# A change to a kernel

A Trainium2 kernel in raw Bass. Each change is traced through the code before it is run; then its result is given, and at the end why.

## The inputs

The reference program's inputs, by name, type and shape:

~~~text
x: float32 [5000, 128]
src: int32 [85000]
dst: int32 [85000]
L0_gnn_W: float32 [128, 128]
L0_gnn_b: float32 [128]
L1_gnn_W_edge: float32 [128, 256]
L1_gnn_W_node: float32 [128, 128]
L1_gnn_b_node: float32 [128]
L2_gnn_W1: float32 [128, 128]
L2_gnn_a_src1: float32 [16, 8]
L2_gnn_a_dst1: float32 [16, 8]
L2_gnn_b1: float32 [128]
L2_gnn_W2: float32 [128, 128]
L2_gnn_a_src2: float32 [16, 8]
L2_gnn_a_dst2: float32 [16, 8]
L2_gnn_b2: float32 [128]
L3_gnn_Wq: float32 [128, 128]
L3_gnn_bq: float32 [128]
L3_gnn_Wk: float32 [128, 128]
L3_gnn_bk: float32 [128]
L3_gnn_Wv: float32 [128, 128]
L3_gnn_bv: float32 [128]
L3_gnn_Wskip: float32 [128, 128]
L3_gnn_bskip: float32 [128]
~~~

## The kernel

This version passes the check below. Parts that the changes do not touch are left out, as marked.

~~~python
from contextlib import ExitStack
import concourse.bass as bass
from concourse import mybir
F32 = mybir.dt.float32
BF16 = mybir.dt.bfloat16
I32 = mybir.dt.int32
ALU = mybir.AluOpType
ACT = mybir.ActivationFunctionType
AX = mybir.AxisListType
P = 128
G = 8
RING = 4
H = 2
SLOTS = 8
# ... lines 15 to 18 left out
class Count:
    def __init__(self, sem, per=1, by=1):
        self.sem, self.per, self.by, self.base = sem, per, by, 0
    def __call__(self, r, k=None):
        return self.sem, (r * self.per + (self.per if k is None else k + 1)) * self.by + self.base
    def close(self, rounds):
        self.base += rounds * self.per * self.by
class Place:
# ... lines 27 to 29 left out
    def plus(self, d):
        at = self.k + d
        return Place(self.i + at // RING, at % RING, self.g + d, self.n)
    def has(self, d):
        return not isinstance(self.g, int) or 0 <= self.g + d < self.n
def sweep(eng, n, turn, early=0, late=0, tail=0):
# ... lines 36 to 44 left out
def program(nc, x, src, dst, w0, b0, w_edge, w_node, b_node, w1, as1, ad1, b1, w2, as2, ad2, b2,
            wq, bq, wk, bk, wv, bv, wskip, bskip, out):
    N, D = x.shape
    E = src.shape[0]
    T = -(-E // P)
    NB = -(-N // P)
    NP = NB * P
    STEPS = T + NB - 1
    NG = -(-STEPS // G)
    SC = -(-(NG * G) // P)
    SP_ = SC * P
    NT = -(-T // G)
    FULL, REST = N // P, N % P
    UNITS = NB // H
    HEADS1, HEADS3 = as1.shape[0], 2
    Q_SCALE = float(D // HEADS3) ** -0.5
    DH = D + HEADS1
    PLACES, STRIDE, BANK = 9, 170, 512
# ... lines 63 to 70 left out
    src_steps = nc.dram_tensor("src_steps", [P, SP_], I32, kind="Internal").ap()
# ... lines 72 to 74 left out
    with ctx:
        def sb(name, shape, dt=F32):
            return ctx.enter_context(nc.sbuf_tensor(name, shape, dt))
        def sem(name):
            return ctx.enter_context(nc.semaphore(name))
        X = sb("X", [P, NB, D])
# ... lines 81 to 87 left out
        srcT = sb("srcT", [P, SP_], I32)
# ... lines 89 to 96 left out
        ident = sb("ident", [P, P])
        identb = sb("identb", [P, P], BF16)
        stageD = sb("stageD", [P, 2, G, 3 * HEADS1], BF16)
        zerob = sb("zerob", [1, 512], BF16)
        rows_of_edges = sb("rows_of_edges", [P, RING * G * 2 * D + HEADS1 + G * D])
        flatG = rows_of_edges[:, 0:RING * G * 2 * D]
        GT = flatG.rearrange("p (r g w) -> p r g w", r=RING, g=G)
        prod = rows_of_edges[:, RING * G * 2 * D + HEADS1:].rearrange("p (g e) -> p g e", g=G)
        slots_of_steps = sb("slots_of_steps", [1, SP_], I32)
        tiles_needed = sb("tiles_needed", [1, NG * 2 + 1], I32)
        tiles_over = sb("tiles_over", [1, NT - RING], I32)
# ... lines 108 to 111 left out
        srcI = sb("srcI", [P, RING, G], I32)
        O = sb("O", [P, 2, G, P])
        Ob = sb("Ob", [P, RING, G, P], BF16)
        Ot = sb("Ot", [P, RING, G, P], BF16)
# ... lines 116 to 122 stand in the diff
        lastmax1 = sb("lastmax1", [P, 2, G, HEADS1 + 1])
        lastmax2 = sb("lastmax2", [P, 2, G, HEADS1 + 1], BF16)
        tmax = sb("tmax", [P, 2, G * HEADS1])
        pen = sb("pen", [P, 2, G])
# ... lines 127 to 136 left out
        psDS = ctx.enter_context(nc.psum_tensor("psDS", [P, 3 * BANK], F32))
        psD = psDS[:, 0:2 * BANK].rearrange("p (g e) -> p g e", g=G)
        psS = psDS[:, 2 * BANK:3 * BANK]
        psA = ctx.enter_context(nc.psum_tensor("psA", [P, G, 256], F32))
# ... lines 141 to 149 stand in the diff
            return ap.rearrange("p g (h c) -> p g h c", h=h)
        def at_block(t, b, w):
            return t[:, bass.ds(b, 1), 0:w].rearrange("p o w -> p (o w)")
        apart_sem = sem("apart")
# ... lines 154 to 156 left out
        def loaded(eng, which, table, g, n, most, of=None, for_waits=False):
            if (eng.engine, which) not in reg_sets:
                reg_sets[eng.engine, which] = [eng.alloc_register(f"{which}_{j}") for j in range(n)]
            regs = reg_sets[eng.engine, which]
            eng.load(regs, table[0:1, bass.ds(g * (of or n), n)])
            if for_waits:
                if (eng.engine, which, "held") not in reg_sets:
                    reg_sets[eng.engine, which, "held"] = [eng.alloc_register(f"{which}_held_{j}") for j in range(n)]
                held = reg_sets[eng.engine, which, "held"]
                for r, to in zip(regs, held):
                    eng.reg_alu(to, r, 0, ALU.max)
                regs = held
# ... lines 169 to 180 stand in the diff
        ring_hot = [Count(sem(f"hot{r}"), 1, 16) for r in range(RING)]
        ring_hotT = [Count(sem(f"hotT{r}"), 1, 16) for r in range(RING)]
        iota_laid = sem("iota_laid")
        ring_first = [Count(sem(f"first{r}"), 1, 16) for r in range(RING)]
        whole, whole_exp = Count(sem("whole"), 8), Count(sem("whole_exp"), 2)
# ... lines 186 to 216 left out
        rows = [flatG[:, i * SP_:(i + 1) * SP_].rearrange("p (c e) -> p c e", c=SC) for i in range(8)]
# ... lines 218 to 228 left out
        with nc.Block() as block:
# ... lines 230 to 259 left out
            def _(eng):
# ... lines 261 to 267 left out
                eng.memset(ident[:, :], 0.0).then_inc(c_sem, 1)
# ... lines 269 to 284 left out
            def _(eng):
                eng.wait_ge(c_sem, 15)
                eng.tensor_copy(iota, iota_i).then_inc(c_sem, 1)
                eng.tensor_copy(identb[:, :], ident[:, :]).then_inc(c_sem, 1)
# ... lines 289 to 296 left out
                for k in range(4):
                    eng.tensor_scalar(adiag[:, k, :], hmask[:, :], acol[:, k:k + 1], None, ALU.mult).then_inc(c_sem, 1)
# ... lines 299 to 311 left out
        with nc.Block() as block:
# ... lines 313 to 406 left out
            def _(eng):
# ... lines 408 to 415 left out
                eng.dma_start(src_steps.rearrange("p (c s) -> p c s", c=SC), tile_rows).then_inc(first_stored, 16)
# ... lines 417 to 431 left out
            def _(eng):
# ... lines 433 to 460 left out
                eng.wait_ge(prepared, marks["slots out"])
# ... lines 462 to 474 left out
        slots = [slice(r * H, (r + 1) * H) for r in range(SLOTS)]
# ... lines 476 to 483 left out
        class Unit:
# ... lines 485 to 494 left out
            def at(self, t):
# ... lines 496 to 526 left out
        def store_nodes(eng, u, table):
# ... lines 528 to 530 left out
            eng.dma_start(to[:, :, 0:D], n.at(selfX)).then_inc(rows_stored.sem, 16)
            eng.dma_start(to[:, :, D:DH], n.at(nodeS)).then_inc(rows_stored.sem, 16)
# ... lines 533 to 549 left out
        def norm_scale(eng, n):
# ... lines 551 to 553 left out
            eng.scalar_tensor_tensor(out=n.st[0][:, 0:H].unsqueeze(2), in0=n.moments[:, :, 0:1], scalar=-1.0,
                                     in1=n.st[1][:, 0:H].unsqueeze(2), op0=ALU.mult, op1=ALU.mult).then_inc(shifted.sem, 1)
# ... lines 556 to 562 left out
        def copy_turned(eng, n, after, c):
            eng.wait_ge(*after(n.u))
            eng.copy(n.YT, n.turned).then_inc(c.sem, 1)
        def close(counts, rounds):
            for c in counts:
                c.close(rounds)
# ... lines 569 to 597 left out
        def own_shares(eng, n, eps, op):
            if H * n.u % G:
                return
            of, to = (t[:, H * n.u:H * n.u + G] for t in (deg, share))
# ... lines 602 to 612 left out
        class SumToMlp:
# ... lines 614 to 637 left out
            def scalar(self, eng, unit):
                if n := unit(7):
                    eng.wait_ge(*made2(n.u))
                    eng.copy(n.Y, n.ps[:, :, 0:D]).then_inc(kept.sem, 1)
# ... lines 642 to 667 left out
        class MlpToGat:
# ... lines 669 to 672 left out
            def vector(self, eng, unit):
                if n := unit(1):
# ... lines 675 to 683 left out
                    eng.scalar_tensor_tensor(out=n.at(X), in0=n.Y, scalar=0.0, in1=n.at(X), op0=ALU.max,
                                             op1=ALU.add).then_inc(xnew.sem, 1)
# ... lines 686 to 726 left out
        def gat_rows(eng, n):
            eng.wait_ge(*made2(n.u))
            eng.copy(n.at(nodeMS[:, :, :, :].rearrange("p b k h -> p b (k h)")), n.ps[:, :, D:D + 2 * HEADS1])
            eng.copy(n.at(selfX), n.ps[:, :, 0:D]).then_inc(kept.sem, 1)
        gat_counts = (flip2, lhs2, made2, kept)
        def weighted_mean(eng, n, h, op, eps):
            c = D // h
            of = n.at(acc)[:, :, 0:D + h].rearrange("p g (h c) -> p g h c", h=h)
            den = n.st[0][:, 0:H * h].rearrange("p (g h) -> p g h", h=h)
            eng.tensor_scalar(den.unsqueeze(3), of[:, :, :, c:c + 1], eps, None, op).then_inc(own.sem, 1)
# ... lines 737 to 739 left out
            eng.tensor_tensor(heads(n.Y, h), of[:, :, :, 0:c], wide(den, c), ALU.mult).then_inc(mean.sem, 1)
# ... lines 741 to 751 left out
        def shares_early_2(eng):
# ... lines 753 to 755 left out
            eng.wait_ge(*added(NG - 3))
            eng.tensor_tensor(s.unsqueeze(3), w, m.unsqueeze(3), ALU.mult).then_inc(early.sem, 1)
            eng.wait_ge(*early(0, 3))
            eng.wait_ge(*early_exp(0, 1))
            eng.tensor_tensor(s, s, own_s, ALU.add).then_inc(early.sem, 1)
            eng.wait_ge(*early(0, 4))
            eng.tensor_scalar(s, s, SOFTMAX_EPS, None, ALU.add).then_inc(early.sem, 1)
# ... lines 763 to 766 left out
        def shares_early_4(eng):
            s, m, own_s = (t[:, early_blocks, :] for t in (shares, nodeM, nodeS))
            eng.wait_ge(*early(0, 6))
            eng.tensor_tensor(m, m, s, ALU.mult).then_inc(early.sem, 1)
            eng.tensor_tensor(own_s, own_s, s, ALU.mult).then_inc(early.sem, 1)
# ... lines 772 to 776 left out
        def shares_1(eng):
            s, m, own_s = (t[:, late_blocks, :] for t in (shares, nodeM, nodeS))
            eng.wait_ge(*noted(NG - 1))
            eng.tensor_tensor(s, m, own_s, ALU.max).then_inc(whole.sem, 1)
            eng.wait_ge(*whole(0, 0))
            eng.tensor_tensor(m, m, s, ALU.subtract).then_inc(whole.sem, 1)
            eng.tensor_tensor(own_s, own_s, s, ALU.subtract).then_inc(whole.sem, 1)
        def shares_exp(eng):
            eng.wait_ge(*whole(0, 1))
            eng.activation(nodeM[:, late_blocks, :], nodeM[:, late_blocks, :], ACT.Exp).then_inc(whole_exp.sem, 1)
            eng.wait_ge(*whole(0, 2))
            eng.activation(nodeS[:, late_blocks, :], nodeS[:, late_blocks, :], ACT.Exp).then_inc(whole_exp.sem, 1)
        def shares_2(eng):
            s, m, own_s, w = (t[:, late_blocks, :] for t in (shares, nodeM, nodeS, sums_of_weights))
            eng.wait_ge(*whole(0, 2))
            eng.wait_ge(*whole_exp(0, 0))
            eng.tensor_tensor(s.unsqueeze(3), w, m.unsqueeze(3), ALU.mult).then_inc(whole.sem, 1)
            eng.wait_ge(*whole(0, 3))
            eng.wait_ge(*whole_exp(0, 1))
            eng.scalar_tensor_tensor(out=s, in0=s, scalar=SOFTMAX_EPS, in1=own_s, op0=ALU.add, op1=ALU.add).then_inc(whole.sem, 1)
            eng.wait_ge(*whole(0, 4))
            eng.reciprocal(s, s).then_inc(whole.sem, 1)
            eng.wait_ge(*whole(0, 5))
            eng.tensor_tensor(m, m, s, ALU.mult).then_inc(whole.sem, 1)
            eng.tensor_tensor(own_s, own_s, s, ALU.mult).then_inc(whole.sem, 1)
            eng.wait_ge(*whole(0, 7))
        def shares_known(eng, u):
            if H * u < FIRST_LATE:
                eng.wait_ge(*early(0, 8))
            else:
                eng.wait_ge(*whole(0, 7))
        LATE_TICK = 6
        def weighed_sums(eng, n):
            c = D // HEADS1
            of = n.at(acc)[:, :, 0:DH].rearrange("p g (h c) -> p g h c", h=HEADS1)
            eng.tensor_tensor(heads(n.Y, HEADS1), of[:, :, :, 0:c], wide(n.at(nodeM), c), ALU.mult).then_inc(mean.sem, 1)
# ... lines 813 to 816 left out
        class GatToGat:
# ... lines 818 to 827 left out
            def vector(self, eng):
                eng.wait_ge(*added(NG - 1))
                for t, unit in enumerate(units(8)):
                    if t == LATE_TICK:
                        shares_2(eng)
                    if n := unit(5):
                        slot_free(eng, n, made2)
                        eng.wait_ge(*powered(n.u))
                        eng.tensor_scalar(n.Y2, n.Y2, -1.0, None, ALU.add).then_inc(lowered.sem, 1)
# ... lines 837 to 843 left out
            def gpsimd(self, eng):
                shares_early_2(eng)
                shares_early_4(eng)
                for u in range(UNITS):
                    n = Unit(u)
                    shares_known(eng, u)
                    eng.wait_ge(*sums(NG - 1))
# ... lines 851 to 882 left out
        class GatToDot:
# ... lines 884 to 893 left out
            def vector(self, eng):
                eng.wait_ge(*added(NG - 1))
                for t, unit in enumerate(units(9, in_two_banks)):
                    if t == LATE_TICK:
                        shares_2(eng)
                    if n := unit(9):
                        eng.wait_ge(*lowered(n.u))
                        eng.tensor_tensor(n.at(X), n.front[:, :, D:2 * D], n.at(X), ALU.add).then_inc(skipped.sem, 1)
                    if n := unit(7):
                        row_slot_free(eng, n)
                        eng.wait_ge(*made2(n.u))
                        eng.tensor_tensor(n.R, n.ps, bias_row(4, 2), ALU.add).then_inc(kept.sem, 1)
                    if n := unit(2):
                        norm_scale(eng, n)
                    if n := unit(0):
# ... lines 909 to 913 left out
                        eng.tensor_tensor(n.at(X), n.at(X), n.Y, ALU.add).then_inc(xnew.sem, 1)
                        eng.wait_ge(*xnew(n.u))
                        norm_moments(eng, n)
            def gpsimd(self, eng):
# ... lines 918 to 920 left out
                for u in range(UNITS):
                    n = Unit(u)
                    shares_known(eng, u)
                    eng.wait_ge(*sums(NG - 1))
# ... lines 925 to 927 left out
                    eng.tensor_tensor(n.at(X), n.at(X), n.Y2, ALU.add).then_inc(biased.sem, 1)
            def scalar(self, eng):
                shares_exp(eng)
                for unit in units(9, in_two_banks):
                    if n := unit(8):
                        eng.wait_ge(*made3(n.u))
                        eng.activation(n.at(nodeQ), n.front[:, :, 0:D], ACT.Copy, scale=Q_SCALE).then_inc(lowered.sem, 1)
                    if n := unit(5):
                        eng.wait_ge(*flip2(n.u))
                        eng.copy(n.YT, n.front[:, :, 0:P]).then_inc(lhs2.sem, 1)
# ... lines 938 to 967 left out
        class DotToOut:
# ... lines 969 to 978 left out
            def vector_2(self, eng):
                eng.wait_ge(*added(NG - 2))
                for u in range(self.EARLY):
                    self.unit(eng, u)
            def vector(self, eng):
                eng.wait_ge(*added(NG - 1))
                for u in range(self.EARLY, UNITS):
                    self.unit(eng, u)
            def gpsimd(self, eng):
                eng.wait_ge(leaned.sem, leaned.base)
                for u in range(UNITS):
                    n = Unit(u, in_dot_pass)
                    eng.wait_ge(*mean(u))
                    eng.tensor_tensor(n.at(X), n.at(X), n.Y, ALU.add).then_inc(xnew.sem, 1)
# ... lines 993 to 1007 left out
        def fetch_groups(eng, n, table, release):
            tables_stored(eng)
            def turn(p):
                eng.wait_ge(*release(p.g - RING))
                eng.wait_ge(*index(p.g))
                apart(eng)
                for j in range(G):
                    eng.indirect_dma_start(
                        out=GT[:, p.k, j, 0:table.shape[1]], out_offset=None, in_=table,
                        in_offset=bass.IndirectOffsetOnAxis(ap=srcI[:, p.k, j:j + 1], axis=0),
                    ).then_inc(ring_tiles[p.k].sem, 16)
            sweep(eng, n, turn)
        def fetch_tiles(eng, table, over):
            tables_stored(eng)
            to = by_tiles(table.shape[1])[1]
            def has_landed(n):
                eng.wait_ge(*ring_tiles[n % RING](n // RING, min(G, T - n * G) - 1))
                eng.sem_inc(landed.sem, 1)
            for n in range(NT):
                k = n % RING
                if n >= RING:
                    eng.wait_ge(*over(loaded(eng, "over", tiles_over, n - RING, 1, NG - 1, for_waits=True)[0]))
                    apart(eng)
                for t in range(n * G, min(n * G + G, T)):
                    eng.indirect_dma_start(
                        out=to[:, t % (RING * G), :], out_offset=None, in_=table,
                        in_offset=bass.IndirectOffsetOnAxis(ap=srcT[:, t:t + 1], axis=0),
                    ).then_inc(ring_tiles[k].sem, 16)
                    if t % G == G // 2 and n:
                        has_landed(n - 1)
# ... lines 1038 to 1045 stand in the diff
            parts = [(0, G // 2, need[0]), (G // 2, G, need[1])]
            if last:
                parts = [(0, G - 1, loaded(eng, "needed_last", tiles_needed, 2 * NG, 1, NT - 1, for_waits=True)[0]), (G - 1, G, NT - 1)]
            for a, z, group in parts:
                eng.wait_ge(*landed(group))
                if eng.engine == nc.tensor.engine:
                    apart(eng)
                for j in range(a, z):
                    ins = of(j, ring[:, bass.ds(at[j], 1), :].rearrange("p o w -> p (o w)"))
            return ins
        def tiles_closed():
            landed.close(NT)
            for k in range(RING):
                ring_tiles[k].base += 16 * len([t for t in range(T) if t // G % RING == k])
        def copy_index(eng, p):
            if not (isinstance(p.i, int) and p.i <= 0):
                eng.wait_ge(*ring_tiles[p.k](p.i - 1))
            eng.copy(srcI[:, p.k, :], srcT[:, bass.ds(p.g * G, G)]).then_inc(index.sem, 1)
        def turn_32(eng, p):
            eng.wait_ge(*ring_hotT[p.k](p.i))
            eng.wait_ge(*toedge(p.g - 2))
            eng.copy(Ot32[:, p.q, :, :], Ot[:, p.k, :, :]).then_inc(turned32.sem, 1)
        def rows_to_edges(eng, p, b, half=None):
            if not half:
                eng.wait_ge(*turned32(p.g))
                eng.wait_ge(*prodded(p.g - 1))
            for j in range(G) if half is None else range(half * G // 2, (half + 1) * G // 2):
                ins = eng.matmul(psD[:, j, :], Ot32[:, p.q, j, :], at_block(nodeQ, b[j], D), start=True, stop=True)
            if half != 0:
                ins.then_inc(toedge.sem, 1)
# ... lines 1076 to 1086 left out
        def add_to_x(eng, c):
            for q in range(4):
                part = X[:, q * NB // 4:(q + 1) * NB // 4, :]
                eng.tensor_tensor(part, part, bias[:, c:c + 1, :].to_broadcast([P, NB // 4, D]), ALU.add).then_inc(leaned.sem, 1)
# ... lines 1091 to 1097 left out
        one = top(consts[:, 1, :])
        def zero_places(eng):
            for a in range(0, G * P, BANK):
                eng.matmul(flatA[:, a:a + BANK], zerob[0:1, 0:P], zerob[0:1, 0:BANK], start=True, stop=False,
                           skip_group_check=True)
# ... lines 1103 to 1105 left out
        def add_group(eng, p, count):
            b = loaded(eng, "block", blk, p.g, 1, NB - 1, G)
            a = acc[:, bass.ds(b[0], G), 0:D]
            eng.wait_ge(*sums(p.g))
            if count:
                d = deg[:, bass.ds(b[0], G)]
                eng.wait_ge(*counted(p.g - 1))
                eng.tensor_tensor(d, d, degrees, ALU.add).then_inc(counted.sem, 1)
            eng.wait_ge(*added(p.g - 1))
            eng.tensor_tensor(a, a, turned_sums, ALU.add).then_inc(added.sem, 1)
# ... lines 1116 to 1119 left out
        def sum_pass(table, phase):
            with nc.Block() as block:
# ... lines 1122 to 1141 left out
                def _(eng):
                    def turn(p):
                        if p.has(1):
                            a = p.plus(1)
                            eng.wait_ge(*onehot(a.g))
                            eng.wait_ge(*sums(a.g - 2))
                            eng.copy(O[:, a.q, :, :], Ob[:, a.k, :, :]).then_inc(onehot32.sem, 1)
# ... lines 1149 to 1151 left out
                            eng.copy(Ot[:, a.k, :, :], psT[:, :, :]).then_inc(onehotT.sem, 1)
# ... lines 1153 to 1157 left out
                def _(eng):
# ... lines 1159 to 1161 left out
                    def turn(p):
                        if p.has(2):
                            a = p.plus(2)
                            eng.wait_ge(*turned(a.g - RING))
                            eng.wait_ge(*onehot32(a.g - RING))
                            eng.wait_ge(*sums(a.g - RING))
                            if not (isinstance(a.i, int) and a.i <= 0):
                                eng.wait_ge(*ring_hot[a.k](a.i - 1))
                            eng.tensor_tensor(Ob[:, a.k, :, :], psS[:, 0:P].unsqueeze(1).to_broadcast([P, G, P]),
                                              wide(slotT[:, bass.ds(a.g * G, G)], P), ALU.is_equal).then_inc(onehot.sem, 1)
                        if isinstance(p.g, int) and p.g == 0:
                            restart(eng)
                            add_to_x(eng, 0)
                        if p.has(-1):
# ... lines 1176 to 1182 stand in the diff
                    rest_of_units(eng, phase, phase.vector)
                @block.tensor
                def _(eng):
                    def turn(p):
                        if p.has(1):
                            a = p.plus(1)
# ... lines 1189 to 1194 left out
                        if p.has(0):
                            eng.wait_ge(*onehot32(p.g))
                            eng.wait_ge(*added(p.g - 1))
# ... lines 1198 to 1204 left out
                            eng.wait_ge(*copied(p.g))
                            for j in range(G):
                                ins = sum_of_step(eng, place[j], by_tiles(D)[0][:, p.k, j, :], O[:, p.q, j, :], j == G - 1)
                            ins.then_inc(sums.sem, 1)
# ... lines 1209 to 1211 left out
            close((onehot, turned, onehotT, onehot32, sums, counted, copied, added), NG)
            tiles_closed()
            hots_closed()
            phase.over()
        def mlp_pass(table, phase):
            with nc.Block() as block:
                @block.gpsimd
                def _(eng):
                    fetch_tiles(eng, table, toedge)
# ... lines 1221 to 1228 stand in the diff
                    def turn(p):
                        if p.has(1):
                            a = p.plus(1)
                            turn_32(eng, a)
                            eng.wait_ge(*ring_hot[a.k](a.i))
                            eng.wait_ge(*sums(a.g - 2))
                            eng.copy(O[:, a.q, :, :], Ob[:, a.k, :, :]).then_inc(onehot32.sem, 1)
                        begin_units(eng, phase, phase.scalar, p, 0)
                        if p.has(1):
                            eng.wait_ge(*toedge(a.g))
                            eng.wait_ge(*sums(a.g - 2))
                            eng.activation(V[:, a.q, :, 0:D], psD[:, :, :], ACT.Relu).then_inc(values.sem, 1)
# ... lines 1241 to 1255 left out
                def _(eng):
                    def turn(p):
                        if p.has(1):
                            a = p.plus(1)
                            b = loaded(eng, "blocks", blk, a.g, G, NB - 1)
                            eng.wait_ge(*turned32(a.g))
                            eng.wait_ge(*values(a.g - 1))
# ... lines 1263 to 1269 stand in the diff
                            eng.wait_ge(*added(p.g - 1))
                            place = loaded(eng, "places", blk_rel, p.g, G, G - 1)
                            zero_places(eng)
                            eng.wait_ge(*values(p.g))
                            for j in range(G):
                                ins = sum_of_step(eng, place[j], V[:, p.q, j, 0:D], O[:, p.q, j, :], j == G - 1)
                            ins.then_inc(sums.sem, 1)
# ... lines 1277 to 1279 left out
            close((onehot32, turned32, toedge, values, sums, added), NG)
            tiles_closed()
            hots_closed()
            phase.over()
        def softmax_pass(kind, table, h, phase, to_x=None):
# ... lines 1285 to 1296 stand in the diff
                                   .rearrange("p m (n w) -> p m n w", w=STRIDE)[:, :, :, 0:VW] for t in (sums_at, last_sums_at))
            def is_last(p):
                return isinstance(p.g, int) and p.g == NG - 1
            def by_head(ap):
                return ap.rearrange("p (g h) -> p g h", g=G)
            def by_step(ap):
                return ap.rearrange("p (h g) -> p h g", g=G)
            def act_stage(eng, p):
# ... lines 1305 to 1311 stand in the diff
                ins.then_inc(staged.sem, 1)
            def act_onehot32(eng, p):
                eng.wait_ge(*ring_hot[p.k](p.i))
                eng.wait_ge(*sums(p.g - 2))
                eng.copy(O[:, p.q, :, :], Ob[:, p.k, :, :]).then_inc(onehot32.sem, 1)
            def act_flags(eng, p):
                eng.wait_ge(*nmax(p.g - 2))
                eng.copy(lastmax2[:, p.q, :, h:h + 1], lastT[:, bass.ds(p.g * G, G)].unsqueeze(2)).then_inc(flagged.sem, 1)
                eng.wait_ge(*newMed(p.g - 2))
                eng.copy(by_step(reset[:, p.q, 0, 0:HG]), ahead[:, bass.ds(p.g, 1), :].to_broadcast([P, h, G]))
                eng.copy(by_step(reset[:, p.q, 1, 0:HG]), back[:, bass.ds(p.g, 1), :].to_broadcast([P, h, G]))\
                   .then_inc(resets.sem, 1)
            def act_note(eng, p):
                b = loaded(eng, "blocks", blk, p.g, G, NB - 1)
                eng.wait_ge(*newMed(p.g))
                apart(eng)
                for j in range(G):
# ... lines 1329 to 1333 left out
                    eng.copy(at_block(nodeM, b[j], h), by_step(newM[:, p.q, 0:HG])[:, :, j]).then_inc(noted.sem, 1)
            def act_rescale(eng, p):
                eng.wait_ge(*drop(p.g))
                eng.wait_ge(*scaled(p.g - 2))
# ... lines 1338 to 1344 stand in the diff
                apart(eng)
                eng.copy(last_places if is_last(p) else places, consts[:, 0:1, :].unsqueeze(1).to_broadcast([P, 3, 3, VW]))\
                   .then_inc(emptied.sem, 1)
            def act_weight(eng, p):
                eng.wait_ge(*bound(p.g))
                eng.wait_ge(*values(p.g - 1))
                eng.activation(factors, by_head(below[:, p.q, 0:HG]), ACT.Exp).then_inc(factor.sem, 1)
                eng.wait_ge(*sums(p.g - 2))
                v = V[:, p.q, :, 0:VW].rearrange("p g (h c) -> p g h c", h=h)
                eng.activation(v[:, :, :, C:C + 1], by_head(below[:, p.q, 0:HG]).unsqueeze(3), ACT.Exp).then_inc(weight.sem, 1)
# ... lines 1355 to 1366 stand in the diff
                eng.transpose(logT, lg[:, p.q, 0:HG], ident[:, :]).then_inc(logitT.sem, 1)
            def pe_segT(eng, p):
                eng.wait_ge(*segmax(p.g))
                if HG < P:
                    apart(eng)
                eng.transpose(segR, seg[0:HG, p.q, :], ident[0:HG, 0:HG]).then_inc(segT.sem, 1)
            def pe_maxima(eng, p):
                eng.wait_ge(*ring_hot[p.k](p.i))
                eng.wait_ge(*flagged(p.g))
                eng.wait_ge(*lastmax2ed(p.g))
                eng.wait_ge(*belowed(p.g - 1))
# ... lines 1378 to 1382 left out
            def pe_maxedge(eng, p):
# ... lines 1384 to 1388 left out
                ins.then_inc(maxedge.sem, 1)
            def pe_places(eng, p):
                return loaded(eng, "places", blk_off, p.g, G, 2 * BANK + STRIDE)
            def pe_sums(eng, p, off):
                eng.wait_ge(*values(p.g))
                eng.wait_ge(*weight(p.g))
                eng.wait_ge(*onehot32(p.g))
                eng.wait_ge(*emptied(p.g))
                apart(eng)
                for j in range(G):
                    to = (last_sums_at if is_last(p) else sums_at)[:, bass.ds(off[j], VW)]
                    ins = eng.matmul(to, O[:, p.q, j, :], V[:, p.q, j, 0:VW], start=False,
                                     stop=j == G - 1, skip_group_check=True)
                ins.then_inc(sums.sem, 1)
            def dve_parts(eng):
# ... lines 1404 to 1407 left out
                eng.tensor_copy(nodeD[:, :, 1, :], top(rest)).then_inc(parted.sem, 1)
                eng.tensor_tensor(nodeD[:, :, 2, :], rest, top(rest), ALU.subtract).then_inc(parted.sem, 1)
                eng.tensor_tensor(nodeS, nodeS, nodeM, ALU.add).then_inc(parted.sem, 1)
                eng.wait_ge(*parted(0, 4))
                eng.scalar_tensor_tensor(out=nodeS, in0=nodeS, scalar=0.2, in1=nodeS, op0=ALU.mult, op1=ALU.max)\
                   .then_inc(parted.sem, 1)
# ... lines 1414 to 1429 stand in the diff
                                      ALU.add).then_inc(logit.sem, 1)
            def dve_segmax(eng, p):
                eng.wait_ge(*logitT(p.g))
                eng.wait_ge(*ring_first[p.k](p.i))
                eng.wait_ge(*segT(p.g - 2))
                eng.tensor_tensor_scan(seg[0:HG, p.q, :], first[0:HG, p.k, :], logT, -BIG, ALU.add, ALU.max)\
                   .then_inc(segmax.sem, 1)
            def dve_lastmax(eng, p):
                eng.wait_ge(*segT(p.g))
                eng.wait_ge(*nmax(p.g - 2))
                last = lastT[:, bass.ds(p.g * G, G)]
                of, rest = lastmax[:, p.q, :, 0:h], lastmax1[:, p.q, :, 0:h]
                eng.tensor_tensor(of, by_head(segR), wide(last, h), ALU.mult).then_inc(lastmaxed.sem, 1)
                eng.wait_ge(*lastmaxed(p.g))
                eng.tensor_tensor(rest, of, top(of), ALU.subtract).then_inc(lastmax1ed.sem, 1)
# ... lines 1445 to 1450 left out
            def dve_tmax(eng, p):
                eng.wait_ge(*pens(p.g))
                eng.tensor_tensor(by_step(tmax[:, p.q, 0:HG]).rearrange("p h g -> p g h"), maxima[:, :, 0:h],
                                  wide(pen[:, p.q, :], h), ALU.add).then_inc(tmaxed.sem, 1)
            def dve_max(eng, p):
# ... lines 1456 to 1464 left out
                eng.tensor_tensor_scan(run, reset[:, p.q, 0, 0:HG], t, -BIG, ALU.add, ALU.max).then_inc(forward.sem, 1)
                eng.wait_ge(*forward(p.g))
                eng.wait_ge(*maxedge(p.g - 2))
# ... lines 1468 to 1480 left out
            def dve_below(eng, p):
                eng.wait_ge(*maxedge(p.g))
                eng.wait_ge(*weight(p.g - 2))
                eng.tensor_tensor(by_head(below[:, p.q, 0:HG]), by_head(lg[:, p.q, 0:HG]), edge_max, ALU.subtract)\
                   .then_inc(belowed.sem, 1)
                eng.wait_ge(*belowed(p.g))
                eng.tensor_scalar(below[:, p.q, 0:HG], below[:, p.q, 0:HG], 0.0, None, ALU.min).then_inc(bound.sem, 1)
            def dve_values(eng, p):
# ... lines 1489 to 1496 stand in the diff
                eng.wait_ge(*rescale(p.g))
                eng.wait_ge(*added(p.g - 1))
                eng.tensor_tensor(a, a, wide(resc[:, p.q, 0:h], C + 1), ALU.mult).then_inc(scaled.sem, 1)
                eng.wait_ge(*sums(p.g))
                eng.wait_ge(*scaled(p.g))
                to = acc[:, bass.ds(b[0], PLACES), 0:VW].rearrange("p (m n) w -> p m n w", n=3)
                eng.tensor_tensor(to, to, last_places if is_last(p) else places, ALU.add).then_inc(added.sem, 1)
# ... lines 1504 to 1510 stand in the diff
                    def load(p):
                        load_hots(eng, p, (nmax, onehot32), (toedge if gat else turned32, maxedge))
                        eng.wait_ge(*segmax(p.g - RING))
                        apart(eng)
# ... lines 1515 to 1525 stand in the diff
                        if gat and p.has(3):
                            act_stage(eng, p.plus(3))
                        if p.has(1):
                            act_flags(eng, p.plus(1))
                        if p.has(0):
                            act_rescale(eng, p)
                        if is_last(p):
                            if gat:
                                shares_early_exp(eng)
                            act_onehot32(eng, p)
                        if p.has(-1) and not is_last(p.plus(-1)):
                            act_empty(eng, p.plus(-1))
                        if p.has(0):
                            act_weight(eng, p)
                        if is_last(p):
                            act_empty(eng, p)
                        if gat and p.has(0):
# ... lines 1543 to 1549 stand in the diff
                def _(eng):
                    def turn(p):
                        if p.has(-2):
                            off = pe_places(eng, p.plus(-2))
                        if not gat and p.has(2):
                            b = loaded(eng, "blocks", blk, p.g + 2, G, NB - 1)
                            if isinstance(p.g, int) and p.g == -2:
# ... lines 1557 to 1562 stand in the diff
                            pe_logitT(eng, p.plus(1))
                        if p.has(0):
                            pe_maxedge(eng, p)
                        if not gat and p.has(2):
                            rows_to_edges(eng, p.plus(2), b, 0)
                        if p.has(1):
                            pe_segT(eng, p.plus(1))
                        if p.has(2):
                            if gat:
                                pe_toedge(eng, p.plus(2))
# ... lines 1573 to 1577 left out
                def _(eng):
# ... lines 1579 to 1581 left out
                    else:
                        for q in range(4):
                            part = nodeQ[:, q * NB // 4:(q + 1) * NB // 4, :]
                            eng.tensor_tensor(part, part, bias[:, 6:7, :].to_broadcast([P, NB // 4, D]), ALU.add)\
                               .then_inc(queried.sem, 1)
                    restart(eng)
                    if to_x is not None:
                        add_to_x(eng, to_x)
                    eng.memset(lastmax[:, :, :, h:h + 1], 0.0)
                    eng.memset(lastmax1[:, :, :, h:h + 1], 0.0)
                    def turn(p):
                        if gat:
                            if p.has(0):
# ... lines 1595 to 1602 stand in the diff
                                dve_logit(eng, p.plus(1))
                            if p.has(0):
                                dve_max(eng, p)
                        else:
                            if p.has(1):
                                dve_prod(eng, p.plus(1))
                                dve_logit(eng, p.plus(1))
# ... lines 1610 to 1620 left out
                        if p.has(1):
                            dve_segmax(eng, p.plus(1))
                        if p.has(0):
                            dve_below(eng, p)
                        if gat and p.has(1):
                            dve_lastmax(eng, p.plus(1))
                        if p.has(0):
                            dve_values(eng, p)
                        if not gat and p.has(1):
# ... lines 1630 to 1642 stand in the diff
                ring_first[k].close(len(range(k, NG, RING)))
        T0, T1, T2, T3, T4 = tables
        norm_phase(T0)
        with nc.Block() as block:
# ... lines 1647 to 1651 left out
        softmax_pass("gat", T2, HEADS1, GatToGat(T3))
# ... lines 1653 to 1673 left out
~~~

## The check

Each version is built for the chip and then run in the instruction-level simulator with its race detector on. The run must end, and the outputs must be finite and agree with the reference within bounds. A version can fail by a data race, a semaphore race, a deadlock, NaN or inf, wrong values, a read of memory that it has not written, or a refusal by the build. The simulator fills memory that was never written with NaN and refuses most reads of bytes that still belong to an earlier tile.

## Change 1, to the kernel above

~~~diff
--- before.py
+++ after.py
@@ -116,7 +116,6 @@
         Ot32 = sb("Ot32", [P, 2, G, P])
         V = sb("V", [P, 2, G, DH])
         lg = sb("lg", [P, 2, G * HEADS1])
-        lg2 = sb("lg2", [P, G * HEADS1])
         first = sb("first", [P, RING, P])
         seg = sb("seg", [P, 2, P])
         lastmax = sb("lastmax", [P, 2, G, HEADS1 + 1])
@@ -141,9 +140,9 @@
         def top(ap):
             return ap.bitcast(BF16)[..., 1::2]
         def by_tiles(w):
-            size = RING * G * w
-            return (rows_of_edges[:, 0:size].rearrange("p (r g w) -> p r g w", r=RING, g=G),
-                    rows_of_edges[:, size:2 * size].rearrange("p (n w) -> p n w", w=w))
+            size, whole = RING * G * w, RING * G * 2 * D
+            return (rows_of_edges[:, 0:RING * G * D].rearrange("p (r g w) -> p r g w", r=RING, g=G),
+                    rows_of_edges[:, whole - size:whole].rearrange("p (n w) -> p n w", w=w))
         def wide(ap, n):
             return ap.unsqueeze(len(ap.shape)).to_broadcast([*ap.shape, n])
         def heads(ap, h):
@@ -169,12 +168,12 @@
             return [eng.snap(r, min_val=0, max_val=most) for r in regs]
         index, staged, onehot, onehot32, turned, onehotT, turned32, toedge, prodded, logit, logitT, segmax, segT, flagged, lastmaxed, \
             lastmax1ed, lastmax2ed, nmax, pens, tmaxed, resets, carried, forward, newMed, newM1ed, newM2ed, drop, rescale, noted, counted, \
-            maxedge, belowed, bound, factor, weight, values, emptied, sums, scaled, added = credited = [
+            maxedge, belowed, bound, factor, weight, values, emptied, sums, scaled, halved, added = credited = [
                 Count(sem(name)) for name in (
                     "index", "staged", "onehot", "onehot32", "turned", "onehotT", "turned32", "toedge", "prodded", "logit", "logitT", "segmax",
                     "segT", "flagged", "lastmaxed", "lastmax1ed", "lastmax2ed", "nmax", "pens", "tmaxed", "resets", "carried",
                     "forward", "newMed", "newM1ed", "newM2ed", "drop", "rescale", "noted", "counted", "maxedge", "belowed", "bound",
-                    "factor", "weight", "values", "emptied", "sums", "scaled", "added")]
+                    "factor", "weight", "values", "emptied", "sums", "scaled", "halved", "added")]
         noted.per = G
         ring_tiles = [Count(sem(f"tiles{r}"), G, 16) for r in range(RING)]
         landed, copied, src_loaded = Count(sem("landed")), Count(sem("copied")), sem("src_loaded")
@@ -1038,8 +1037,8 @@
             if T % G <= G // 2:
                 has_landed(NT - 2)
             has_landed(NT - 1)
-        def landed_steps(eng, p, of):
-            ring = by_tiles(D)[1]
+        def landed_steps(eng, p, w, of):
+            ring = by_tiles(w)[1]
             last = isinstance(p.g, int) and p.g == NG - 1
             at = loaded(eng, "slots", slots_of_steps, p.g, G, RING * G - 1)
             need = loaded(eng, "need", tiles_needed, p.g, 2, NT - 1, for_waits=True)
@@ -1176,7 +1175,7 @@
                             add_group(eng, p.plus(-1), True)
                         if p.has(0):
                             eng.wait_ge(*sums(p.g - RING))
-                            landed_steps(eng, p, lambda j, rows: eng.tensor_copy(by_tiles(D)[0][:, p.k, j, :], rows)).then_inc(copied.sem, 1)
+                            landed_steps(eng, p, D, lambda j, rows: eng.tensor_copy(by_tiles(D)[0][:, p.k, j, :], rows)).then_inc(copied.sem, 1)
                         for half in range(2):
                             begin_units(eng, phase, phase.vector, p, half)
                     sweep(eng, NG, turn, early=2, late=1)
@@ -1221,8 +1220,6 @@
                 @block.sync
                 def _(eng):
                     sweep(eng, NG, lambda p: load_hots(eng, p, (onehot32,), (turned32,)))
-                    eng.wait_ge(*landed(NT - 1))
-                    eng.dma_start(srcT[:, :], src_steps).then_inc(src_loaded, 16)
                     phase.sync(eng)
                 @block.scalar
                 def _(eng):
@@ -1263,7 +1260,7 @@
                             def both_rows(j, rows):
                                 eng.matmul(psD[:, j, :], Ot32[:, a.q, j, :], at_block(nodeQ, b[j], D), start=True, stop=False)
                                 return eng.matmul(psD[:, j, :], ident[:, :], rows, start=False, stop=True)
-                            landed_steps(eng, a, both_rows).then_inc(toedge.sem, 1)
+                            landed_steps(eng, a, D, both_rows).then_inc(toedge.sem, 1)
                         begin_units(eng, phase, phase.tensor, p, 0)
                         if p.has(0):
                             eng.wait_ge(*onehot32(p.g))
@@ -1285,12 +1282,11 @@
             gat = kind == "gat"
             HG, C = h * G, D // h
             VW = D + h
-            f0 = 0 if gat else D
             flatT = psT[:, :, :].rearrange("p g e -> p (g e)").bitcast(F32)
             logT, segR = flatT[0:HG, 0:P], flatT[:, P:P + HG]
             maxima = psS[:, 0:G * (h + 1)].rearrange("p (g w) -> p g w", g=G)
             edge_max = psS[:, 256:256 + HG].rearrange("p (g h) -> p g h", g=G)
-            dst_logits = psD[:, :, :].rearrange("p g e -> p (g e)")[:, 0:HG].rearrange("p (g h) -> p g h", g=G)
+            logits = psD[:, :, :].rearrange("p g e -> p (g e)")[:, 0:HG].rearrange("p (g h) -> p g h", g=G)
             factors = flatA[:, 3 * BANK:3 * BANK + HG].rearrange("p (g h) -> p g h", g=G)
             sums_at, last_sums_at = flatA[:, 0:3 * BANK], psDS[:, :]
             places, last_places = (t.rearrange("p (m e) -> p m e", e=BANK)[:, :, 0:3 * STRIDE]
@@ -1305,7 +1301,7 @@
                 b = loaded(eng, "staged", blk, p.g, G, NB - 1)
                 if isinstance(p.g, int) and p.g == 0:
                     eng.wait_ge(*parted(0))
-                eng.wait_ge(*toedge(p.g - 2))
+                eng.wait_ge(*halved(p.g - 2))
                 apart(eng)
                 for j in range(G):
                     ins = eng.copy(stageD[:, p.q, j, :], nodeD[:, bass.ds(b[j], 1), :, :].rearrange("p o k w -> p (o k w)"))
@@ -1338,7 +1334,7 @@
                 eng.activation(resc[:, p.q, 0:h], diff[:, p.q, 0:h], ACT.Exp).then_inc(rescale.sem, 1)
             def act_empty(eng, p):
                 if is_last(p):
-                    eng.wait_ge(*prodded(p.g))
+                    eng.wait_ge(*(logit if gat else prodded)(p.g))
                     eng.wait_ge(*belowed(p.g))
                 else:
                     eng.wait_ge(*added(p.g - 1))
@@ -1355,12 +1351,16 @@
             def pe_toedge(eng, p):
                 eng.wait_ge(*staged(p.g))
                 eng.wait_ge(*ring_hotT[p.k](p.i))
-                eng.wait_ge(*prodded(p.g - 1))
+                eng.wait_ge(*logit(p.g - 1))
                 for j in range(G):
                     for part in range(3):
-                        ins = eng.matmul(dst_logits[:, j, :], Ot[:, p.k, j, :], stageD[:, p.q, j, part * h:(part + 1) * h],
-                                         start=part == 0, stop=part == 2)
-                ins.then_inc(toedge.sem, 1)
+                        ins = eng.matmul(logits[:, j, :], Ot[:, p.k, j, :], stageD[:, p.q, j, part * h:(part + 1) * h],
+                                         start=part == 0, stop=False, skip_group_check=True)
+                ins.then_inc(halved.sem, 1)
+            def pe_add_sources(eng, p):
+                def one_step(j, rows):
+                    return eng.matmul(logits[:, j, :], ident[:, :], rows[:, D:D + h], start=False, stop=True, skip_group_check=True)
+                landed_steps(eng, p, VW, one_step).then_inc(toedge.sem, 1)
             def pe_logitT(eng, p):
                 eng.wait_ge(*logit(p.g))
                 eng.wait_ge(*lastmaxed(p.g - 1))
@@ -1414,16 +1414,12 @@
             def dve_prod(eng, p):
                 eng.wait_ge(*ring_tiles[p.k](p.i))
                 eng.wait_ge(*toedge(p.g))
-                if gat:
-                    eng.tensor_tensor(by_head(lg2[:, 0:HG]), dst_logits, GT[:, p.k, :, D:D + h], ALU.add)\
-                       .then_inc(prodded.sem, 1)
-                else:
-                    eng.tensor_tensor(prod[:, :, :], psD[:, :, :], GT[:, p.k, :, 0:D], ALU.mult).then_inc(prodded.sem, 1)
+                eng.tensor_tensor(prod[:, :, :], psD[:, :, :], GT[:, p.k, :, 0:D], ALU.mult).then_inc(prodded.sem, 1)
             def dve_logit(eng, p):
-                eng.wait_ge(*prodded(p.g))
+                eng.wait_ge(*(toedge if gat else prodded)(p.g))
                 eng.wait_ge(*belowed(p.g - 2))
                 if gat:
-                    eng.scalar_tensor_tensor(out=lg[:, p.q, 0:HG], in0=lg2[:, 0:HG], scalar=0.2, in1=lg2[:, 0:HG],
+                    eng.scalar_tensor_tensor(out=by_head(lg[:, p.q, 0:HG]), in0=logits, scalar=0.2, in1=logits,
                                              op0=ALU.mult, op1=ALU.max).then_inc(logit.sem, 1)
                 else:
                     eng.tensor_reduce(lg[:, p.q, 0:HG], prod[:, :, :].rearrange("p g (h c) -> p (g h) c", h=h), AX.X,
@@ -1489,8 +1485,15 @@
                 eng.wait_ge(*factor(p.g))
                 eng.wait_ge(*sums(p.g - 2))
                 v = V[:, p.q, :, 0:VW].rearrange("p g (h c) -> p g h c", h=h)
-                eng.tensor_tensor(v[:, :, :, 0:C], heads(GT[:, p.k, :, f0:f0 + D], h), wide(factors, C), ALU.mult)\
-                   .then_inc(values.sem, 1)
+                if gat:
+                    at = loaded(eng, "slots", slots_of_steps, p.g, G, RING * G - 1)
+                    for j in range(G):
+                        rows = by_tiles(VW)[1][:, bass.ds(at[j], 1), 0:D].rearrange("p o (h c) -> p (o h) c", h=h)
+                        ins = eng.tensor_tensor(v[:, j, :, 0:C], rows, wide(factors[:, j, :], C), ALU.mult)
+                    ins.then_inc(values.sem, 1)
+                else:
+                    eng.tensor_tensor(v[:, :, :, 0:C], heads(GT[:, p.k, :, D:2 * D], h), wide(factors, C), ALU.mult)\
+                       .then_inc(values.sem, 1)
             def dve_add(eng, p):
                 b = loaded(eng, "block", blk, p.g, 1, NB - 1, G)
                 a = at_block(acc, b[0], VW).rearrange("p (h c) -> p h c", h=h)
@@ -1504,7 +1507,10 @@
             with nc.Block() as block:
                 @block.gpsimd
                 def _(eng):
-                    fetch_groups(eng, NG, table, values)
+                    if gat:
+                        fetch_tiles(eng, table, values)
+                    else:
+                        fetch_groups(eng, NG, table, values)
                     phase.gpsimd(eng)
                 @block.sync
                 def _(eng):
@@ -1515,11 +1521,14 @@
                         eng.dma_start(first[0:HG, p.k, :], first_drams[h][bass.ds(p.g * HG, HG), :])\
                            .then_inc(ring_first[p.k].sem, 16)
                     sweep(eng, NG, load)
+                    if to_x == 3:
+                        eng.wait_ge(*landed(NT - 1))
+                        eng.dma_start(srcT[:, :], src_steps).then_inc(src_loaded, 16)
                     phase.sync(eng)
                 @block.scalar
                 def _(eng):
                     def turn(p):
-                        if p.has(RING):
+                        if not gat and p.has(RING):
                             copy_index(eng, p.plus(RING))
                         if not gat and p.has(2):
                             turn_32(eng, p.plus(2))
@@ -1543,7 +1552,8 @@
                             act_note(eng, p)
                         if p.has(0) and not is_last(p):
                             act_onehot32(eng, p)
-                    eng.wait_ge(src_loaded, 16)
+                    if not gat:
+                        eng.wait_ge(src_loaded, 16)
                     sweep(eng, NG, turn, early=RING, late=1)
                     phase.scalar(eng)
                 @block.tensor
@@ -1557,6 +1567,8 @@
                                 eng.wait_ge(*queried(0))
                         if p.has(0):
                             pe_maxima(eng, p)
+                        if gat and p.has(1):
+                            pe_add_sources(eng, p.plus(1))
                         if p.has(-2):
                             pe_sums(eng, p.plus(-2), off)
                         if p.has(1):
@@ -1595,8 +1607,6 @@
                                 dve_pen(eng, p)
                             if isinstance(p.g, int) and p.g == NG - 2:
                                 phase.vector_0(eng)
-                            if p.has(1):
-                                dve_prod(eng, p.plus(1))
                             if p.has(0):
                                 dve_tmax(eng, p)
                             if p.has(1):
@@ -1630,13 +1640,15 @@
                             dve_lastmax(eng, p.plus(1))
                     sweep(eng, NG, turn, early=2, late=2)
                     phase.vector(eng)
-            index.close(NG)
-            close((onehot32, toedge, prodded, logit, logitT, segmax, segT, flagged, lastmaxed,
+            if gat:
+                halved.close(NG)
+                tiles_closed()
+            else:
+                close((index, prodded), NG)
+            close((onehot32, toedge, logit, logitT, segmax, segT, flagged, lastmaxed,
                    lastmax1ed, lastmax2ed, nmax, pens, tmaxed, resets, carried, forward, newMed, newM1ed, newM2ed, drop, rescale,
                    maxedge, belowed, bound, factor, weight, values, emptied, sums, scaled, added, *([staged, noted] if gat else [turned32])), NG)
             hots_closed()
-            for k in range(RING):
-                ring_tiles[k].close(NG // RING)
             phase.over()
             (parted if gat else queried).close(1)
             for k in range(RING):
~~~

### Trace

1. Hunks in order.
- The `lg2` buffer is removed.
- `by_tiles(w)` now puts the gather ring at `whole - size:whole`, and its first half is always D wide.
- A semaphore `halved` is added to the names and to the counts.
- `landed_steps` takes a width `w`, and its sum and mlp callers pass `D`.
- mlp's sync queue loses the `srcT <- src_steps` DMA.
- `f0` goes, and `dst_logits` is renamed `logits` (psD, columns 0:HG, bank 0 of psDS).
- `act_stage` waits on `halved`. `act_empty` waits on `logit` for gat.
- `pe_toedge` leaves its groups open and increments `halved`.
- The new `pe_add_sources` adds gathered source columns and increments `toedge`.
- `dve_prod` becomes dot-only. `dve_logit` reads `logits` twice from PSUM.
- `dve_values` reads tile slots for gat.
- gpsimd uses `fetch_tiles` for gat, and sync reloads `srcT` when `to_x == 3`.
- scalar's copying of indices and its `src_loaded` wait become dot-only.
- tensor gains `pe_add_sources`, vector loses `dve_prod` for gat, and the closes change.

2. Layout of `by_tiles`. psD is 1024 columns in 8 groups, so D = 128 and `whole` = 4·8·256 = 8192. For w = D, size is 4096 and the ring is 4096:8192, as before. For w = D + h with h = HEADS1, taking h = 4 as an example, size is 4224 and the ring is 3968:8192. That overlaps the D-wide first half by 128 columns, but only `sum_pass` takes that half from `by_tiles`, in another Block. `prod` starts at 8192 + HEADS1, outside the ring. `fetch_tiles` takes `table.shape[1]` while the readers take `VW`; the tables' shape lines are left out, although `store_nodes` writes columns 0:DH and DH equals VW.

3. Who keeps `srcT` in tile order for gat? `fetch_tiles` reads `srcT[:, t:t+1]`, and the step-order reload has moved from mlp to the pass with `to_x == 3`, after `landed(NT - 1)`. The calls that pass `to_x` are left out; the bias indices (0 in sum, 4 to 5 and 6 for dot's k, v and q) suit 3 for the second gat. Scalar in the dot pass waits for `src_loaded` 16 before `copy_index`. The gathers that read the old `srcT` have landed before the DMA, so the order holds on that reading.

4. Could the tile ring deadlock? `landed(m)` is raised in the middle of issuing tile group m+1, which first waits `values(over)` for tile group m-3. The last tile of m-3 is 8m-17 and the first of m is 8m, so at least 17 steps, hence at least 2 step groups, lie between. `pe_add_sources(p+1)` therefore needs at most `values(p-1)`. That value needs `maxedge(p-1)` and `sums(p-3)`, both issued in PE turn p-1, ahead of turn p. Scalar's `act_stage(p+2)` in turn p-1 needs `halved(p)`, issued in PE turn p-2. No cycle appears.

5. WAR on the gather slots. PE reads columns D:D+h before `toedge(g)`, and DVE reads 0:D before `values(g)`. `values(g)` follows `factor`, `bound`, `belowed` and `logit`, and `logit` waits `toedge(g)`. Releasing on `values` therefore covers both readers. DVE's reads come after the landing because PE waited on `landed` before `toedge`.

6. PSUM access to bank 0 of psDS. `pe_toedge(g)` waits `logit(g-1)`, so DVE has finished reading before PE overwrites. `dve_logit(g)` waits `toedge(g)`, raised by the last add. In the last group, scalar's `act_empty` writes `last_places` after `logit(p.g)`. These accesses are ordered.

7. Does the accumulation survive between `pe_toedge` and `pe_add_sources`? For each j, the writer is
`ins = eng.matmul(logits[:, j, :], ..., start=part == 0, stop=False, skip_group_check=True)`.
All eight j slices lie in columns 0:HG of one 2 KiB bank, over the same partitions.
- j = 0: part 0 clears the bank's bits, writes columns 0:h and sets their bits; parts 1 and 2 add. The data is complete.
- j = 1: part 0 has `start=True` again. The Trainium skill's PSUM page says the zero region is the whole bank times the quadrants written, so the bits of columns 0:h are cleared while their data stays.
- j = 4, in the middle, clears the bits of j = 0..3 likewise.
- j = 7: after its three parts, only columns 7h:8h have bits set. `halved` then goes up.

8. One turn later `pe_add_sources` runs
`eng.matmul(logits[:, j, :], ident[:, :], rows[:, D:D + h], start=False, stop=True, skip_group_check=True)`.
For j = 0 the bits are clear, so the source logit overwrites the destination logit. The same holds for j = 1..6. Only j = 7 gets the sum. Between the two, the printed PE work goes to psS (bank 2 of psDS), and nothing restores the bits of those columns. The group check that might object is switched off. Before the change, each j's three parts ran together and the sum with the source was made on DVE, so no group was reopened. mlp's `both_rows` also finishes each j before starting the next.

9. Effect: seven steps in eight lose the destination logit before the leaky slope in `dve_logit`. Each edge's lg is then leaky(source) instead of leaky(source + destination). The leaky slope is nonlinear, and nodeS, built in `dve_parts` from `nodeS + nodeM`, keeps both terms. The self weight and the edge weights no longer share a scale, so the softmax changes. All terms stay finite, since they are still lowered by a maximum and clipped with `ALU.min` at 0.

10. Operands of the new `dve_logit`: `in0=logits, ..., in1=logits`, both in PSUM. The skill's PSUM page allows a VectorE instruction one tensor input from PSUM; given two, the chip reads the second as zeros and reports no error. `lg2` used to avoid this. With zeros the result would be max(0.2x, 0), which is also wrong and finite. A chip reading zeros means such an instruction can get through a build, yet a refusal by a builder check remains possible; the printed lines do not settle it.

11. Remaining places. The per-j `values` instructions have one PSUM input (`factors`) and one SBUF input. The `ident` matmul takes two fp32 SBUF operands. `halved`, `toedge` and `landed` close by NG, NG and NT. Dot no longer closes `ring_tiles`; in the printed code no fetch follows it. `index` and `prodded` close only where they are incremented.

12. Weighing. Step 8's loss of partial sums is certain in every step group and on every schedule, in both gat passes. Step 10 points to the same kind of result, or less probably to a refusal. The synchronisation traced shows no race and no cycle. The forecast is that the version builds, runs to its end and gives finite outputs that disagree with the reference.

Verdict before the run: it gives wrong values (chance of passing: 9 in 100).

### Result

The version was refused by the build.

~~~text
AssertionError: scalar_tensor_tensor: in0 and in1 cannot both be in PSUM; an instruction reads at most one non-scalar input from PSUM (copy one to SBUF first)
  line 1641, in _: sweep(eng, NG, turn, early=2, late=2)
  line 39, in sweep: turn(Place(p // RING, p % RING, p, n))
  line 1613, in turn: dve_logit(eng, p.plus(1))
  line 1422, in dve_logit: eng.scalar_tensor_tensor(out=by_head(lg[:, p.q, 0:HG]), in0=logits, scalar=0.2, in1=logits,
~~~

## Trying a fix

Step 10 found the refusal: `in0=logits` and `in1=logits` in `dve_logit`, line 1422, are both PSUM inputs. Steps 7 and 8 found the second fault, the repeated `start`. The repair supplies one SBUF input, ordered by `prodded`, and one clearing matmul per step group.

~~~diff
--- before.py
+++ after.py
@@ -1353,8 +1353,9 @@
                 eng.wait_ge(*ring_hotT[p.k](p.i))
                 eng.wait_ge(*logit(p.g - 1))
+                eng.matmul(psDS[:, 0:HG], zerob[0:1, 0:P], zerob[0:1, 0:HG], start=True, stop=False, skip_group_check=True)
                 for j in range(G):
                     for part in range(3):
                         ins = eng.matmul(logits[:, j, :], Ot[:, p.k, j, :], stageD[:, p.q, j, part * h:(part + 1) * h],
-                                         start=part == 0, stop=False, skip_group_check=True)
+                                         start=False, stop=False, skip_group_check=True)
                 ins.then_inc(halved.sem, 1)
             def pe_add_sources(eng, p):
@@ -1420,6 +1421,8 @@
                 eng.wait_ge(*belowed(p.g - 2))
                 if gat:
-                    eng.scalar_tensor_tensor(out=by_head(lg[:, p.q, 0:HG]), in0=logits, scalar=0.2, in1=logits,
-                                             op0=ALU.mult, op1=ALU.max).then_inc(logit.sem, 1)
+                    to = by_head(lg[:, p.q, 0:HG])
+                    eng.tensor_scalar(to, logits, 0.2, None, ALU.mult).then_inc(prodded.sem, 1)
+                    eng.wait_ge(*prodded(p.g))
+                    eng.tensor_tensor(to, logits, to, ALU.max).then_inc(logit.sem, 1)
                 else:
                     eng.tensor_reduce(lg[:, p.q, 0:HG], prod[:, :, :].rearrange("p g (h c) -> p (g h) c", h=h), AX.X,
@@ -1645,6 +1648,6 @@
                 tiles_closed()
             else:
-                close((index, prodded), NG)
-            close((onehot32, toedge, logit, logitT, segmax, segT, flagged, lastmaxed,
+                index.close(NG)
+            close((onehot32, toedge, prodded, logit, logitT, segmax, segT, flagged, lastmaxed,
                    lastmax1ed, lastmax2ed, nmax, pens, tmaxed, resets, carried, forward, newMed, newM1ed, newM2ed, drop, rescale,
                    maxedge, belowed, bound, factor, weight, values, emptied, sums, scaled, added, *([staged, noted] if gat else [turned32])), NG)
~~~

The scaled logits go to `lg`, and the maximum then reads one PSUM and one SBUF input after `prodded`. One zero matmul clears and covers columns 0:HG, so every later part and source adds. `prodded` again closes by NG in both kinds. The remaining risk lies in left-out lines: the table widths, the call with `to_x` 3, the register count of the new slot loads, and the initial memset of `zerob`, which is likely. Chance of passing: 77 in 100.

The patched version passed the check.

The run confirms the four edits together; no run tested the zeroing matmul alone, and the patched version was not run on a chip. The patch cures the operand fault for the check. The source sum stays on PE and `lg2` stays removed. It gives up the single-instruction `dve_logit`, and PE issues one more matmul per step group. The forecast's memset of `zerob` is a guess at left-out lines.

## Why change 1 failed

The deciding rule is that a VectorE instruction may take at most one tensor input from PSUM, as the Trainium skill's PSUM page states. It makes no difference that both inputs name the same bytes. Before the change, `dve_prod` added one PSUM and one SBUF input into `lg2`, and the leaky slope read only SBUF.

On a chip. The build refuses this version, so no program exists and nothing reaches a chip.

The trace in hindsight. Step 10 reached the operands and the rule, then said the printed lines did not settle a refusal. The section on the fix says that step 10 found the refusal, but that step found only the operands and the rule, and the message showed the refusal. It took a statement about silicon reading zeros as a sign that the instruction "can get through a build". That statement says nothing of this builder's checks, and the check lists a refusal by the build among the ways to fail.

Step 12 ranked wrong values first as certain on every schedule, though a refusal while building comes before any value exists.

Steps 7 to 9 followed a second fault, the repeated `start=part == 0` in one bank. By the PSUM page, that loses seven of eight destination logits. No run showed it, because the refused version produced no values. The patched version lacks it: one matmul of `zerob` with `start=True` covers columns 0:HG, and every later matmul into them for that step group has `start=False`.

To carry over. When a change drops an SBUF copy and feeds a PSUM view to a VectorE instruction, count the non-scalar inputs that lie in PSUM; one view passed as both `in0` and `in1` counts as two. Weigh a broken operand rule as a refusal by the build before weighing the values it would give.
